# A change to a kernel

A Trainium2 kernel in raw Bass. Each change is traced through the code before it is run; then its result is given, and at the end why.

## The inputs

From the reference program:

~~~python
kernel_name = 'mk_metaformer_d1_conv_nhwc256_r2_0e5ce5'
~~~

The reference program's inputs, by name, type and shape:

~~~text
x: float32 [1, 192, 192, 128]
L0_conv_l_pair: float32 [1, 192, 192, 128]
L0_conv_protein_pair: float32 [1, 192, 192, 128]
L0_conv_inter_pair: float32 [1, 192, 192, 128]
L0_conv_z_mask: float32 [1, 192, 192]
L0_conv_ln_g: float32 [128]
L0_conv_ln_b: float32 [128]
L0_conv_lnc_g: float32 [64]
L0_conv_lnc_b: float32 [64]
L0_conv_Wg1: float32 [128, 64]
L0_conv_bg1: float32 [64]
L0_conv_Wg2: float32 [128, 64]
L0_conv_bg2: float32 [64]
L0_conv_Wg3: float32 [128, 64]
L0_conv_bg3: float32 [64]
L0_conv_W1: float32 [128, 64]
L0_conv_b1: float32 [64]
L0_conv_W2: float32 [128, 64]
L0_conv_b2: float32 [64]
L0_conv_W3: float32 [128, 64]
L0_conv_b3: float32 [64]
L0_conv_Wend: float32 [128, 128]
L0_conv_bend: float32 [128]
L0_conv_Wsum: float32 [64, 128]
L0_conv_bsum: float32 [128]
L0_ffn_Wr: float32 [128, 8]
L0_ffn_br: float32 [8]
L0_ffn_W1: float32 [8, 128, 256]
L0_ffn_b1: float32 [8, 256]
L0_ffn_W2: float32 [8, 256, 128]
L0_ffn_b2: float32 [8, 128]
L0_ffn_gamma: float32 [128]
L0_ffn_beta: float32 [128]
~~~

## The kernel

This version passes the check below. Parts that the changes do not touch are left out, as marked.

~~~python
from contextlib import ExitStack
import concourse.bass as bass
from concourse import mybir
F32 = mybir.dt.float32
F32R = mybir.dt.float32r
I32 = mybir.dt.int32
ALU = mybir.AluOpType
ACT = mybir.ActivationFunctionType
AX = mybir.AxisListType
P = 128
N = 192
CH = 128
HID = 64
# ... lines 14 to 21 left out
NCG = HID // CC
# ... lines 23 to 32 left out
def need(eng, sem, value):
    if isinstance(value, int) and value <= 0:
        return
    eng.wait_ge(sem, value)
# ... lines 37 to 43 left out
def load_tiles(eng, dst, src, n, sem, tiles=(0, TPB)):
# ... lines 45 to 72 left out
def ln_step(nc, dve, step, stepped, before, stats, work, channels, mulv, addv, rstd, shift, plus=0.0):
# ... lines 74 to 79 left out
        ins = v.tensor_tensor(work[:, 0:2, :].rearrange("p k w -> p w k"), stats[:, :, 1:3], stats[:, :, 4:6], ALU.add)
    elif step == 1:
        ins = v.tensor_tensor(diff, stats[:, :, 1], stats[:, :, 4], ALU.subtract)
    elif step == 2:
        ins = v.scalar_tensor_tensor(sq, diff, 0.25 * mulv, diff, ALU.mult, ALU.mult)
    elif step == 3:
        ins = v.scalar_tensor_tensor(var, m2, mulv / channels, sq, ALU.mult, ALU.add)
    elif step == 4:
        ins = v.tensor_scalar(var, var, addv, None, ALU.add)
    elif step < 5 + RSQRT_STEPS:
        ins = rsqrt_step(v, step - 5, y, t, var)
    else:
        ins = v.scalar_tensor_tensor(shift, mean2, -0.5, y, ALU.mult, ALU.mult)
# ... lines 93 to 102 left out
    of = stats[:, lo:hi].rearrange("p k w s -> p (k w) s")
# ... lines 104 to 106 left out
        ins = v.tensor_tensor(work[:, 0:2, lo:hi, :].rearrange("p q k w -> p (k w) q"), of[:, :, 1:3], of[:, :, 4:6], ALU.add)
    elif step == 1:
        ins = v.tensor_tensor(diff, of[:, :, 1], of[:, :, 4], ALU.subtract)
    elif step == 2:
        ins = v.scalar_tensor_tensor(sq, diff, 0.25, diff, ALU.mult, ALU.mult)
# ... lines 112 to 115 left out
        ins = v.tensor_scalar(var, var, EPS5, None, ALU.add)
    elif step < 5 + RSQRT_STEPS:
        ins = rsqrt_step(v, step - 5, y, t, var)
    else:
        ins = v.scalar_tensor_tensor(shift, mean2, -0.5, y, ALU.mult, ALU.mult)
    ins.then_inc(stepped, 1)
def setup_parts(nc, d, s, ctx, ps):
    sb = lambda name, shape, dt=F32: ctx.enter_context(nc.sbuf_tensor(name, shape, dt))
    sem = lambda name: ctx.enter_context(nc.semaphore(name))
# ... lines 125 to 129 left out
    foldc = sb("foldc", [HID, P])
# ... lines 131 to 139 left out
    row = lambda ap: ap.rearrange("(o c) -> o c", o=1)
# ... lines 141 to 144 left out
    for off, w, b in gate_order:
        loads += [(w_raw[:, off:off + HID], d[w]), (bias_row[:, off:off + HID], row(d[b]))]
    more_loads = [(zm_low[:], d["zm"][0:P, :]), (zm_high[:], d["zm"][P:N, :])]
    for h in range(2):
        half = slice(HID * h, HID * h + HID)
        more_loads += [(lnc_g[half, :], col(d["lnc_g"])), (lnc_b[half, :], col(d["lnc_b"])), (ws_raw[half, :], d["Wsum"])]
# ... lines 151 to 157 left out
    def gpsimd(pool):
        for dst, src in more_loads:
            pool.dma_start(dst, src).then_inc(more_loaded, 16)
        nc.gpsimd.memset(s["ident"][:], 0.0).then_inc(ident_made, 1)
        pool.wait_ge(ident_made, 1)
        nc.gpsimd.affine_select(out=s["ident"][:], in_=s["ident"][:], compare_op=ALU.not_equal, fill=1.0,
# ... lines 164 to 166 left out
        nc.gpsimd.memset(s["ws2"][:], 0.0).then_inc(const_made, 1)
    def vector_first(dve):
# ... lines 169 to 176 left out
        v.tensor_scalar(foldc[:], zeros[0:HID, :], lnc_b[0:HID, 0:1], 1.0 / HID, ALU.add, ALU.mult).then_inc(folds_made, 1)
        chain.link(v.tensor_scalar(bias_row[:, 0:512], bias_row[:, 0:512], 1.0 / CH, None, ALU.mult))
        v.tensor_scalar(bias_row[:, 512:640], bias_row[:, 512:640], 1.0 / HID, None, ALU.mult).then_inc(folds_made, 1)
    def vector(dve):
# ... lines 181 to 184 left out
        for h in range(2):
            half = slice(HID * h, HID * h + HID)
            v.scalar_tensor_tensor(s["ws2"][half, CH * h:CH * h + CH], ws_raw[half, :], lnc_g[half, 0:1],
                                   ps[half, 1, 0:CH], ALU.mult, ALU.add)
# ... lines 189 to 195 left out
    def tensor(pe):
        pe.wait_ge(ident_made, 2)
        pe.wait_ge(more_loaded, 16 * len(more_loads))
        ident = s["ident"]
        for bank, cols in ((2, slice(0, P)), (3, slice(P, N)), (4, slice(64, N))):
            m = cols.stop - cols.start
            nc.tensor.transpose(ps[0:m, bank, 0:P], zm_low[:, cols], ident[:])
            nc.tensor.transpose(ps[0:m, bank, P:N], zm_high[:, cols], ident[0:64, 0:64]).then_inc(zm_turned, 1)
# ... lines 204 to 207 left out
        nc.tensor.matmul(ps[:, 1, 0:CH], foldc[:], ws_raw[0:HID, :], start=True, stop=False)
# ... lines 209 to 250 left out
    tiles = stats.shape[1]
# ... lines 252 to 256 left out
        ins = v.tensor_tensor(work[:, 0:2, 0:tiles].rearrange("p q w -> p w q"), stats[:, :, 1:3], stats[:, :, 4:6], ALU.add)
    elif step == 1:
        ins = v.tensor_tensor(diff, stats[:, :, 1], stats[:, :, 4], ALU.subtract)
    elif step == 2:
        ins = v.scalar_tensor_tensor(sq, diff, 0.25, diff, ALU.mult, ALU.mult)
    elif step == 3:
        ins = v.scalar_tensor_tensor(var, m2, 1.0 / CH, sq, ALU.mult, ALU.add)
# ... lines 264 to 267 left out
        ins = rsqrt_step(v, step - 5, y, t, var)
    elif step == LN_STEPS - 1:
        ins = v.scalar_tensor_tensor(shift, mean2, -0.5, y, ALU.mult, ALU.mult)
# ... lines 271 to 283 left out
def operand_loads(bufs, d, name, g, a_lo, a_hi):
    lo, hi = CC * a_lo, CC * a_hi
    high = lambda rows, k: d["s_high"][rows, NCG * k + g, lo:hi]
    to = lambda rows=slice(0, P), shift=0: bufs[name][rows, lo + shift:hi + shift]
    both, first, second = slice(0, P), slice(0, 64), slice(64, P)
# ... lines 289 to 297 left out
def project_phase(nc, d, s):
    with ExitStack() as ctx:
        sb = lambda name, shape, dt=F32: ctx.enter_context(nc.sbuf_tensor(name, shape, dt))
        sem = lambda name: ctx.enter_context(nc.semaphore(name))
# ... lines 302 to 310 left out
        sig = sb("sig_a", [P, 2, 2 * 3 * HID])
        ip_prod = sb("ip_prod", [P, 4, 4 * HID])
        low_out = [sb("low_ab", [P, 3 * NCG, LOW * CC]), sb("low_pp", [P, NCG, LOW * CC]), sb("low_lp", [P, NCG, LOW * CC])]
        high_out = [sb("high_ab", [P, 3 * NCG, HIGH * CC]), sb("high_pp", [P, NCG, HIGH * CC]), sb("high_lp", [P, NCG, HIGH * CC])]
        psT = ctx.enter_context(nc.psum_tensor("psT_a", [P, 2, 512], F32))
        psZ = ctx.enter_context(nc.psum_tensor("psZ_a", [P, 3, 2, 512], F32))
# ... lines 317 to 321 left out
        turned, copied, projected = sem("turned"), sem("copied"), sem("projected")
        gated, masked, multiplied = sem("gated"), sem("masked"), sem("multiplied")
        stored = [sem("stored_ab"), sem("stored_pp"), sem("stored_lp")]
        stored_xT = [sem(f"stored_xT_{k}") for k in range(len(CHUNKS))]
        setup = setup_parts(nc, d, s, ctx, psZ[:].rearrange("p a b c -> p (a b) c"))
        setup_sync, setup_scalar, setup_gpsimd, setup_vector_first, setup_vector, setup_tensor, mask_made = setup
        block = ctx.enter_context(nc.Block())
# ... lines 329 to 345 left out
        def _(sp):
# ... lines 347 to 363 left out
            def store_xT(n, k):
                lo, hi = CHUNKS[k]
                sp.wait_ge(copied, NG_A * n + hi // 2)
# ... lines 367 to 426 left out
        def _(act):
            def op(x, r, b):
                return nc.scalar.activation(x, x, ACT.Identity, bias=b, scale=r)
            def copy_turned(n, count, grp):
                i, g, t0, size = grp
                act.wait_ge(turned, NG_A * n + count + 1)
                need(act, projected, NG_A * n + count - 1)
                if i == 0:
                    for k, (lo, _) in enumerate(CHUNKS):
                        if t0 == lo:
                            need(act, stored_xT[k], 16 * (n + count // NG_A))
                nc.scalar.copy(turned_x(count, i, t0, size), psT[:, count % 2, 0:size * P]).then_inc(copied, 1)
            def body(n, last):
                for G, (i, g, t0, size) in enumerate(GROUPS_A):
# ... lines 441 to 446 left out
                    if i == 0:
                        z = psZ[:, G % 3, :, 3 * HID:6 * HID]
                    else:
                        z = psZ[:, G % 3, 0, :].rearrange("p (t c) -> p t c", t=size)[:, :, HID:2 * HID]
                    need(act, multiplied, NG_A * n + G - 1)
                    nc.scalar.activation(sig[:, G % 2, 0:size * k * HID].rearrange("p (t c) -> p t c", t=size),
                                         z, ACT.Sigmoid).then_inc(gated, 1)
# ... lines 454 to 459 left out
        def _(pool):
# ... lines 461 to 472 left out
            def body(n, last):
                for G, (i, g, t0, size) in enumerate(GROUPS_A):
                    norm(wait, op, normed_pool, n, G, pool_tiles, last)
                    if i == 0:
                        pool.wait_ge(gated, NG_A * n + G + 1)
                        gates = sig[:, G % 2, 0:size * 3 * HID].rearrange("p (t c) -> p t c", t=size)
                        zm = s["mask"][:, bass.ds(TPB * n + t0, size)].unsqueeze(2).broadcast_to([P, size, 3 * HID])
# ... lines 480 to 492 left out
        def _(pe):
            setup_tensor(pe)
            w = s["w_all"]
            pair1 = w[:, 0:6 * HID].rearrange("p (q k c) -> p q k c", q=2, k=3)
            rhs = [w[:, 0:6 * HID], pair1[:, :, 1, :], pair1[:, :, 0, :], pair1[:, :, 0, :]]
            def turn(n, count, grp):
# ... lines 499 to 501 left out
                need(pe, copied, NG_A * n + count - 1)
                for j in range(size):
                    ins = nc.tensor.transpose(psT[:, count % 2, j * P:j * P + P], tiles_in[i][:, t0 + j, :], s["ident"][:])
                ins.then_inc(turned, 1)
            def body(n, last):
                for G, (i, g, t0, size) in enumerate(GROUPS_A):
# ... lines 508 to 510 left out
                    pe.wait_ge(copied, NG_A * n + G + 1)
                    need(pe, multiplied, NG_A * n + G - 2)
                    for j in range(size):
                        out = psZ[:, G % 3, j, 0:6 * HID] if i == 0 else psZ[:, G % 3, 0, j * P:j * P + P]
# ... lines 515 to 520 left out
        def _(dve):
# ... lines 522 to 545 left out
            def body(n, last):
                for G, (i, g, t0, size) in enumerate(GROUPS_A):
# ... lines 548 to 559 left out
                    else:
                        dve.wait_ge(gated, NG_A * n + G + 1)
                    if g == 0 and i < 3:
                        need(dve, stored[i], 48 * n)
                    if i == 0 and g % 2 == 0:
                        need(dve, q_made, QG * (n - 1) + g // 2 + 1)
                    if i == 3:
                        need(dve, q_made, QG * n + g - 3)
# ... lines 568 to 571 left out
                    if i == 0:
                        z = psZ[:, G % 3, :, :]
                        gate = gate[:, 0:size * 3 * HID].rearrange("p (t c) -> p t c", t=size)
                        v.tensor_tensor(out, z[:, :, 0:3 * HID].rearrange("p t (g c) -> p t g c", c=CC),
                                        gate.rearrange("p t (g c) -> p t g c", c=CC), ALU.mult).then_inc(multiplied, 1)
                    else:
                        z = psZ[:, G % 3, 0, :].rearrange("p (t c) -> p t c", t=size)[:, :, 0:HID]
                        gate = gate[:, 0:size * HID].rearrange("p (t c) -> p t c", t=size)
# ... lines 580 to 609 left out
def triangle_phase(nc, d, s):
    with ExitStack() as ctx:
        sb = lambda name, shape, dt=F32: ctx.enter_context(nc.sbuf_tensor(name, shape, dt))
        sem = lambda name: ctx.enter_context(nc.semaphore(name))
# ... lines 614 to 617 left out
        row = lambda par, name, a, c, count=P: flats[par][:, OPERAND_AT[name] + CC * a:OPERAND_AT[name] + CC * (a + count)].rearrange(
            "p (a c) -> p a c", c=CC)[:, :, c]
# ... lines 620 to 622 left out
        psT = ctx.enter_context(nc.psum_tensor("psT_b", [P, 2, 2, 512], F32))
        psO = ctx.enter_context(nc.psum_tensor("psO_b", [P, 4, 512], F32))
        loaded = s["operands_loaded"]
        turned, copied, summed, taken = sem("turned_b"), sem("copied_b"), sem("summed_b"), sem("taken_b")
        packed_act, packed_pool, packed_dve = sem("packed_act"), sem("packed_pool"), sem("packed_dve")
        moved = sem("moved_b")
        block = ctx.enter_context(nc.Block())
# ... lines 630 to 633 left out
        def may_pack(eng, Q):
# ... lines 635 to 637 left out
            need(eng, summed, 2 * (Q - 1))
        def pair_of(operand, Q, rows=slice(0, P)):
# ... lines 640 to 659 left out
        def _(pe):
            ident = s["ident"]
            def turn(Q):
# ... lines 663 to 666 left out
                need(pe, copied, Q - 1)
                wide, high = psT[:, Q % 2, 0, 0:2 * N], psT[:, Q % 2, 1, 0:2 * N]
                ends = lambda ap: ap.rearrange("p (e j) -> p e j", e=2)[:, :, P:N]
                for half, a in ((wide, 0), (high, P)):
                    for e in range(2):
                        nc.tensor.transpose(half[:, N * e:N * e + P], row(par, "ab1_low", a, 2 * q + e), ident[:])
                    ins = nc.tensor.transpose(ends(half), row(par, "ab1_high", a, 2 * q), ident[:])
                ins.then_inc(turned, 1)
            def sides(Q, e):
                return [(sta[:, Q % 2, e, :], mov[:, Q % 2, e, :]) for sta, mov in ((ab1T, pp_now), (lp_now, ab2_now), (sta_now, mov_now))]
            turn(0)
            for Q in range(PAIRS_B):
                pe.wait_ge(copied, Q + 1)
                pe.wait_ge(packed_act, Q + 1)
                pe.wait_ge(packed_pool, Q + 1)
                pe.wait_ge(packed_dve, Q + 1)
                for e in range(2):
                    C = 2 * Q + e
                    need(pe, taken, 2 * (C - 3))
                    for k, (sta, mov) in enumerate(sides(Q, e)):
                        nc.tensor.matmul(psO[:, C % 4, 0:N], sta[:, 0:P], mov, start=(k == 0), stop=(k == 2))
                    if e == 0 and Q + 1 < PAIRS_B:
                        turn(Q + 1)
                for e in range(2):
                    C = 2 * Q + e
                    for k, (sta, mov) in enumerate(sides(Q, e)):
                        for h in range(2):
                            ins = nc.tensor.matmul(psO[64 * h:64 * h + 64, C % 4, N:N + N // 2], sta[:, P:N], high_half(mov, h),
                                                   start=(k == 0), stop=(k == 2))
                    ins.then_inc(summed, 1)
        @block.scalar
        def _(act):
            def move_odd(Q):
                g, par, q = place(Q)
                if q == 0:
                    act.wait_ge(loaded[par], 16 * N_LOADS * (g // 2 + 2 - par))
                nc.scalar.copy(row(par, "ab1_high", 0, 2 * q, N)[64:P], row(par, "ab1_high", 0, 2 * q + 1, N)[0:64]
                               ).then_inc(moved, 1)
            move_odd(0)
            for Q in range(PAIRS_B):
                may_pack(act, Q)
                nc.scalar.copy(pp_now[:, Q % 2], pair_of(pp_low, Q)).then_inc(packed_act, 1)
                act.wait_ge(turned, Q + 1)
                nc.scalar.copy(ab1T[:, Q % 2].rearrange("p e j -> p (e j)"), psT[:, Q % 2, 0, 0:2 * N])
                nc.scalar.copy(sta_now[0:64, Q % 2].rearrange("p e j -> p (e j)"), psT[0:64, Q % 2, 1, 0:2 * N]).then_inc(copied, 1)
                if Q + 1 < PAIRS_B:
                    move_odd(Q + 1)
        @block.gpsimd
        def _(pool):
            for Q in range(PAIRS_B):
                may_pack(pool, Q)
                nc.gpsimd.tensor_copy(lp_now[:, Q % 2], pair_of(lp_low, Q))
                nc.gpsimd.tensor_copy(mov_now[:, Q % 2], pair_of(mov_high, Q)).then_inc(packed_pool, 1)
        @block.vector
        def _(dve):
            tri = s["tri"][:].rearrange("p (n u) c -> p n u c", u=TPB)
            def pack(Q):
                may_pack(dve, Q)
                nc.vector.tensor_copy(ab2_now[:, Q % 2], pair_of(ab2_low, Q))
                nc.vector.tensor_copy(sta_now[64:P, Q % 2], pair_of(sta_high, Q, slice(64, P))).then_inc(packed_dve, 1)
            def add(tiles, part):
                nc.vector.tensor_tensor(tiles, part, tiles, ALU.add).then_inc(taken, 1)
            pack(0)
            for C in range(HID):
                if C % 2 == 0 and C // 2 + 1 < PAIRS_B:
                    pack(C // 2 + 1)
                dve.wait_ge(summed, C + 1)
                src = psO[:, C % 4, :]
                add(tri[:, :, 0:LOW, C], src[:, 0:N].rearrange("p (n u) -> p n u", u=LOW))
                add(tri[:, :, LOW:TPB, C], src[:, N:N + N // 2].rearrange("p (n u) -> p n u", u=HIGH))
PAIRS = TPB // 2
CHUNK_OF = [k for k, (lo, hi) in enumerate(CHUNKS) for _ in range(lo, hi)]
CHAIN_STEPS_C = LN_STEPS + 2
STEPS_C = [[] for _ in range(PAIRS)]
FIRST_STEPS_C = [[] for _ in range(PAIRS)]
for _step in range(CHAIN_STEPS_C):
    STEPS_C[1 + max(0, _step - 1) // 2].append(_step)
    FIRST_STEPS_C[6 + _step // 7].append(_step)
def mix_phase(nc, d, s):
    with ExitStack() as ctx:
        sb = lambda name, shape, dt=F32: ctx.enter_context(nc.sbuf_tensor(name, shape, dt))
        sem = lambda name: ctx.enter_context(nc.semaphore(name))
        x_in, xT_in = mix_buffers(s)
        x2 = sb("x2_c", [P, 2, TPB, CH])
        coefs = sb("coefs_c", [P, 2, 2, KINDS_C, TPB])
        coef_t, coef_2 = coefs[:, :, :, TRI_KIND, :], coefs[:, :, :, X2_KIND, :]
        tri_n = sb("tri_n", [P, 4, 2, HID])
        triT, gate, y = sb("triT_c", [P, 2, P]), sb("end_gate", [P, 2, 2, CH]), sb("y_c", [P, 2, 2, CH])
        stats = sb("stats_c", [P, 2, KINDS_C, TPB, 6])
        stats_t, stats_x = stats[:, :, TRI_KIND], stats[:, :, X2_KIND]
        work = sb("work_c", [P, 6, KINDS_C, TPB])
        psT = ctx.enter_context(nc.psum_tensor("psT_c", [P, 2, 512], F32))
        psZ = ctx.enter_context(nc.psum_tensor("psZ_c", [P, 2, 512], F32))
        psW = ctx.enter_context(nc.psum_tensor("psW_c", [P, 2, 512], F32))
        chunk_sems = lambda name: [sem(f"{name}_{k}") for k in range(len(CHUNKS))]
        loaded_x = s["loaded_x"]
        stored = [chunk_sems(f"stored_x2{par}") for par in range(2)]
        tri_normed_pool, turned, copied, projected, gated, tri_projected = (
            sem(k) for k in ("tri_normed_pool", "turned_c", "copied_c", "projected_c", "gated_c", "tri_projected"))
        tri_normed_act = sem("tri_normed_act")
        statted_t, statted_x, pool_passed = sem("statted_t"), sem("statted_x"), sem("pool_passed_c")
        stepped, shifted_t, coefst_ready, coefs2_ready = (
            sem(k) for k in ("coefs_stepped_c", "shifted_t", "coefst_ready", "coefs2_ready"))
        y_made, x2_made, routed = sem("y_made"), sem("x2_made"), s["routed"]
        block = ctx.enter_context(nc.Block())
        ROUTE_FROM = 10
        def all_pairs(slot, tail=0):
            for m in range(NBLK // 2):
                for par in range(2):
                    for j in range(PAIRS):
                        slot(m, par, j)
            for j in range(tail):
                slot(NBLK // 2, j // PAIRS, j % PAIRS)
        def there(m, par):
            return not isinstance(m, int) or 0 <= 2 * m + par < NBLK
        def after(m, par, j, k):
            if j + k >= PAIRS:
                m, par, j = (m, 1, j - PAIRS) if par == 0 else (m + 1, 0, j - PAIRS)
            return (m, par, j + k) if there(m, par) else None
        def next_block(m, par):
            return (m, 1) if par == 0 else (m + 1, 0)
        def last_block(m, par):
            return (m, 0) if par == 1 else (m - 1, 1)
        def to_measure(m, par, j):
            if isinstance(m, int) and (m, par) == (0, 0):
                block = (0, 1) if j < PAIRS // 2 else (1, 0)
                return [block + (2 * j % PAIRS + i,) for i in range(2)]
            return [(m + 1, par, j)] if there(m + 1, par) else []
        @block.sync
        def _(sp):
            def slot(m, par, j):
                n = 2 * m + par
                for k, (lo, hi) in enumerate(CHUNKS):
                    if j == hi // 2 - 1:
                        if there(m + 1, par):
                            sp.wait_ge(projected, PAIRS * n + hi // 2)
                            load_turned(sp, d, s, n + 2, k)
                        sp.wait_ge(x2_made, PAIRS * n + hi // 2)
                        sp.dma_start(d["s_x2"][bass.ds(n, 1), :, lo * CH:hi * CH].rearrange("o p c -> (o p) c"),
                                     x2[:, par, lo:hi, :].rearrange("p t c -> p (t c)")).then_inc(stored[par][k], 16)
                        if there(m + 1, par):
                            load_tiles(sp, x_in[:, par], d["x"], n + 2, loaded_x[par][k], (lo, hi))
            all_pairs(slot)
            for par in range(2):
                for k in range(len(CHUNKS)):
                    sp.wait_ge(stored[par][k], 16 * NBLK // 2)
        def norm_tri(wait, op, sem_out, m, par, j, which):
            n, t = 2 * m + par, 2 * j + which
            if j == 0:
                wait(coefst_ready, n + 1)
            if not isinstance(m, int) or PAIRS * n + j > 3:
                wait(turned, PAIRS * n + j - 3)
            op(tri_n[:, j % 4, which, :], s["tri"][:, bass.ds(TPB * n + t, 1), :].rearrange("p o c -> p (o c)"),
               coef_t[:, par, 0, t:t + 1], coef_t[:, par, 1, t:t + 1]).then_inc(sem_out, 1)
        @block.scalar
        def _(act):
            def op(out, x, r, b):
                return nc.scalar.activation(out, x, ACT.Identity, bias=b, scale=r)
            def copy_turned(m, par, j):
                c = PAIRS * (2 * m + par) + j
                act.wait_ge(turned, c + 1)
                need(act, tri_projected, c - 1)
                nc.scalar.copy(triT[:, j % 2, :], psT[:, j % 2, 0:P]).then_inc(copied, 1)
            def slot(m, par, j):
                c = PAIRS * (2 * m + par) + j
                three, one = after(m, par, j, 3), after(m, par, j, 1)
                if three:
                    norm_tri(act.wait_ge, op, tri_normed_act, *three, 0)
                if one:
                    copy_turned(*one)
                act.wait_ge(projected, c + 1)
                need(act, y_made, c - 1)
                nc.scalar.activation(gate[:, j % 2], psZ[:, j % 2, 0:2 * CH].rearrange("p (t c) -> p t c", t=2),
                                     ACT.Sigmoid).then_inc(gated, 1)
            for j in range(3):
                norm_tri(act.wait_ge, op, tri_normed_act, 0, 0, j, 0)
            copy_turned(0, 0, 0)
            all_pairs(slot)
        @block.gpsimd
        def _(pool):
            def op(out, x, r, b):
                return nc.gpsimd.tensor_scalar(out, x, r, b, ALU.mult, ALU.add)
            def wait(sem, value):
                wait_by_event(pool, sem, value, pool_passed)
            def slot(m, par, j):
                n = 2 * m + par
                three = after(m, par, j, 3)
                if three:
                    norm_tri(wait, op, tri_normed_pool, *three, 1)
                k = CHUNK_OF[2 * j]
                pool.wait_ge(y_made, PAIRS * n + j + 1)
                if 2 * j == CHUNKS[k][0]:
                    need(pool, stored[par][k], 16 * m)
                    pool.wait_ge(loaded_x[par][k], 16 * CHUNK_DMAS[k] * (m + 1))
                if not isinstance(m, int) or m > 0:
                    pool.wait_ge(routed, PAIRS * (n - 2) + j + 1)
                nc.gpsimd.tensor_tensor(x2[:, par, 2 * j:2 * j + 2, :], y[:, j % 2], x_in[:, par, 2 * j:2 * j + 2, :],
                                        ALU.add).then_inc(x2_made, 1)
            for j in range(3):
                norm_tri(wait, op, tri_normed_pool, 0, 0, j, 1)
            all_pairs(slot)
        @block.tensor
        def _(pe):
            w_end = s["w_all"][:, 6 * HID:6 * HID + CH]
            def turn(m, par, j):
                c = PAIRS * (2 * m + par) + j
                need(pe, copied, c - 1)
                pe.wait_ge(tri_normed_act, c + 1)
                pe.wait_ge(tri_normed_pool, c + 1)
                nc.tensor.transpose(psT[:, j % 2, 0:P], tri_n[:, j % 4].rearrange("p t c -> p (t c)"), s["ident"][:]
                                    ).then_inc(turned, 1)
            def slot(m, par, j):
                n = 2 * m + par
                c = PAIRS * n + j
                if there(m, par):
                    one = after(m, par, j, 1)
                    if one:
                        turn(*one)
                    k = CHUNK_OF[2 * j]
                    if 2 * j == CHUNKS[k][0]:
                        pe.wait_ge(s["loaded_xT"][par][k], 16 * (m + 1))
                    need(pe, gated, c - 1)
                    for i in range(2):
                        ins = nc.tensor.matmul(psZ[:, j % 2, CH * i:CH * i + CH], xT_in[:, par, 2 * j + i, :], w_end,
                                               start=True, stop=True)
# ... lines 892 to 899 stand in the diff
                    (rm, rpar), pair = (m - 1, par), j + PAIRS - ROUTE_FROM
                if there(rm, rpar):
                    if pair == 0:
                        pe.wait_ge(coefs2_ready, 2 * rm + rpar + 1)
                    if pair % 2 == 1:
                        ends = isinstance(rm, int) and 2 * rm + rpar == NBLK - 1 and pair == PAIRS - 1
                        for k in range(4):
                            t = 2 * pair - 2 + k
                            ins = nc.tensor.matmul(s["psR"][32 * k:32 * k + 1, 0:CH], coef_2[:, rpar, 0, t:t + 1], x2[:, rpar, t, :],
                                                   start=False, stop=ends)
                        ins.then_inc(routed, 2)
            nc.tensor.matmul(s["psR"][:, 0:CH], s["ones"][0:HID, :], s["ws2"][0:HID, CH:2 * CH], start=True, stop=False)
            turn(0, 0, 0)
            all_pairs(slot, PAIRS + ROUTE_FROM)
        @block.vector
        def _(dve):
            v = nc.vector
            chain_steps = LN_STEPS + 2
            def stats_tri(m, par, j):
                n = 2 * m + par
                for t in (2 * j, 2 * j + 1):
                    ins = v.bn_stats(stats_t[:, par, t, :], s["tri"][:, bass.ds(TPB * n + t, 1), :].rearrange("p o c -> p (o c)"))
                if j == PAIRS - 1:
                    ins.then_inc(statted_t, 1)
            def coef_step(m, par, step):
                n = 2 * m + par
                before = LN_STEPS * n
                tri_there, x2_there = there(m, par), there(m - 1, par)
                now = coefs[:, par]
                if step < LN_STEPS:
                    if step == 0:
                        if tri_there:
                            dve.wait_ge(statted_t, n + 1)
                        if x2_there:
                            dve.wait_ge(statted_x, n - 1)
                            need(dve, routed, PAIRS * (n - 3) + 2)
                    ln_pair_step(nc, dve, step, stepped, before, stats[:, par], work, (HID if tri_there else 0, CH if x2_there else 0), now)
                elif step == LN_STEPS:
                    dve.wait_ge(stepped, before + LN_STEPS)
                    if tri_there:
                        v.tensor_scalar(now[:, 1, TRI_KIND, :], now[:, 1, TRI_KIND, :], 1.0, None, ALU.add).then_inc(shifted_t, 1)
                    if x2_there:
                        v.tensor_copy(s["coef_2"][:, :, bass.ds(TPB * (n - 2), TPB)], coef_2[:, par]).then_inc(coefs2_ready, 1)
                elif tri_there:
                    dve.wait_ge(shifted_t, n + 1)
                    zm = s["mask"][:, bass.ds(TPB * n, TPB)].unsqueeze(1).broadcast_to([P, 2, TPB])
                    v.tensor_tensor(coef_t[:, par], coef_t[:, par], zm, ALU.mult).then_inc(coefst_ready, 1)
            def stats_x2(m, par, j):
                n = 2 * m + par
                dve.wait_ge(x2_made, PAIRS * n + j + 1)
                for t in (2 * j, 2 * j + 1):
                    ins = v.bn_stats(stats_x[:, par, t, :], x2[:, par, t, :])
                if j == PAIRS - 1:
                    ins.then_inc(statted_x, 1)
            def slot(m, par, j):
                n = 2 * m + par
                now, ahead, behind = there(m, par), there(*next_block(m, par)), there(*last_block(m, par))
                steps = FIRST_STEPS_C[j] if (m, par) == (0, 0) else STEPS_C[j]
                for part in range(max(len(steps), 4)):
                    if (ahead or behind) and part < len(steps):
                        coef_step(*next_block(m, par), steps[part])
                    if part == 1 and now:
                        c = PAIRS * n + j
                        dve.wait_ge(tri_projected, c + 1)
                        dve.wait_ge(gated, c + 1)
                        need(dve, x2_made, c - 1)
                        v.tensor_tensor(y[:, j % 2], psW[:, j % 2, 0:2 * CH].rearrange("p (t c) -> p t c", t=2),
                                        gate[:, j % 2], ALU.mult).then_inc(y_made, 1)
                    if part == 2:
                        if j > 0 and now:
                            stats_x2(m, par, j - 1)
                        if j == 0 and behind:
                            stats_x2(*last_block(m, par), PAIRS - 1)
                    if part == 3:
                        for pair in to_measure(m, par, j):
                            stats_tri(*pair)
            for j in range(PAIRS):
                stats_tri(0, 0, j)
            for step in range(chain_steps):
                coef_step(0, 0, step)
            all_pairs(slot, ROUTE_FROM)
def load_x2(eng, d, s, n, k):
    lo, hi = CHUNKS[k]
    eng.dma_start(s["x2"][:, lo:hi, :].rearrange("p t c -> p (t c)"),
                  d["s_x2"][bass.ds(n, 1), :, lo * CH:hi * CH].rearrange("o p c -> (o p) c")).then_inc(s["x2_loaded"][k], 16)
def norm_x2(nc, s, n, g, i):
    t = 4 * g + i
    r, b = (s["coef_2"][:, q, bass.ds(TPB * n + t, 1)] for q in range(2))
    ins = nc.vector.tensor_scalar(s["xh_d"][:, g % 2, i, :], s["x2"][:, t, :], r, b, ALU.mult, ALU.add)
    if i == 3:
        ins.then_inc(s["normed_d"], 1)
def route_parts(nc, d, s, sb, sem, psH, psY):
    E = EXPERTS
    wr, br = sb("wr", [CH, E]), sb("br", [1, E])
    shift_sum = sb("shift_sum", [P, 1])
    mean, mean_col = sb("mean_rows", [P, CH]), sb("mean_col", [CH, 1])
    vec = sb("router_rows", [1, 12, E])
    scal = sb("router_scalars", [1, 16])
    sq = sb("router_squares", [1, 3, E, E])
    pick = sb("router_picks", [1, 2, E])
    pick_v = sb("router_pick_v", [1, 2, E])
    pick_col, pick_w, b2_weights = sb("pick_col", [E, 2]), sb("pick_w", [E, 2]), sb("b2_weights", [E, P])
    chosen, w_pair = sb("chosen", [1, 2], I32), sb("w_pair", [1, 2])
    chosen_f, val = sb("chosen_f", [1, 2]), sb("chosen_val", [1, 2])
    w_col = sb("w_col", [P, 2])
    w2_raw = sb("w2_raw", [P, NCHUNK, CH])
    b1_all, b2_all = sb("b1_all", [E, FF]), sb("b2_all", [E, CH])
    loaded, below_made, own, own_a = sem("route_loaded"), sem("below_made"), sem("dve_own_r"), sem("act_exp")
    biases_loaded = sem("biases_loaded")
    summed_shift, mean_made, turned, mean_kept, logits = (
        sem(k) for k in ("summed_shift", "mean_made", "mean_turned", "mean_kept", "logits"))
    max_made, probs_ready, gap_made, picks_made, chosen_made = (
        sem(k) for k in ("max_made", "probs_ready", "gap_made", "picks_made", "chosen_made"))
    w1_loaded, w2_loaded = ([sem(f"{name}_loaded_{k}") for k in range(2)] for name in ("w1", "w2"))
    weights_made, weights_spread, picks_turned, picks_kept, w_col_made = (
        sem(k) for k in ("weights_made", "weights_spread", "picks_turned", "picks_kept", "w_col_made"))
    b1_summed, b2_weighted, b2_summed, gelu_ready = (sem(k) for k in ("b1_summed", "b2_weighted", "b2_summed", "gelu_ready"))
    affine_loaded, w1_made, w2_made, b1_made, b2_made = (sem(k) for k in ("affine_loaded", "w1_made", "w2_made", "b1_made", "b2_made"))
    below = sq[:, 2]
    half_of = lambda k: slice(k * FF // P, (k + 1) * FF // P)
    def load_expert(eng, k):
        eng.wait_ge(chosen_made, 1)
        at = bass.ds(eng.value_load(chosen[0:1, k:k + 1], min_val=0, max_val=E - 1), 1)
        eng.dma_start(s["w1"][:, k * FF:(k + 1) * FF], d["W1e"][at].rearrange("o c f -> (o c) f")).then_inc(w1_loaded[k], 16)
        eng.dma_start(w2_raw[:, half_of(k), :], d["W2e"][at].rearrange("o (c p) d -> p (o c) d", p=P)).then_inc(w2_loaded[k], 16)
    def sync(sp):
        sp.dma_start(wr[:], d["Wr"]).then_inc(loaded, 16)
        sp.dma_start(br[:], d["br"].rearrange("(o e) -> o e", o=1)).then_inc(loaded, 16)
        for k in range(len(CHUNKS)):
            load_x2(sp, d, s, 0, k)
        sp.dma_start(b1_all[:], d["b1e"]).then_inc(biases_loaded, 16)
        sp.dma_start(b2_all[:], d["b2e"]).then_inc(biases_loaded, 16)
        for k in ("gamma", "beta"):
            sp.dma_start(s[k][:], d[k].rearrange("(o c) -> o c", o=1).broadcast_to([P, CH])).then_inc(affine_loaded, 16)
        load_expert(sp, 0)
    def scalar(act):
        act.wait_ge(max_made, 1)
        nc.scalar.activation(vec[:, 0], psH[0:1, 1, 0:E], ACT.Exp, bias=scal[:, 0:1], accum_out=scal[:, 1:2]).then_inc(own_a, 1)
        act.wait_ge(probs_ready, 1)
        nc.scalar.activation(vec[:, 3], vec[:, 2], ACT.Exp, bias=scal[:, 3:4], accum_out=scal[:, 4:5]).then_inc(own_a, 1)
        load_expert(act, 1)
        act.wait_ge(gap_made, 1)
        nc.scalar.activation(scal[:, 6:7], scal[:, 5:6], ACT.Exp).then_inc(own_a, 1)
    def gpsimd(pool):
        nc.gpsimd.memset(below, 1.0).then_inc(below_made, 1)
        pool.wait_ge(below_made, 1)
        nc.gpsimd.affine_select(out=below, in_=below, compare_op=ALU.is_gt, fill=0.0, base=0,
                                pattern=[[1, E], [-1, E]], channel_multiplier=0).then_inc(below_made, 1)
        pool.wait_ge(w_col_made, 1)
        for k in range(2):
# ... lines 1050 to 1128 left out
    def split_weights(dve, k):
        v = nc.vector
        cols = slice(k * FF, (k + 1) * FF)
# ... lines 1132 to 1176 left out
def ffn_phase(nc, d, s):
    with ExitStack() as ctx:
        sb = lambda name, shape, dt=F32: ctx.enter_context(nc.sbuf_tensor(name, shape, dt))
        sem = lambda name: ctx.enter_context(nc.semaphore(name))
# ... lines 1181 to 1187 left out
        psT = ctx.enter_context(nc.psum_tensor("psT_d", [P, 2, 512], F32))
        psH = ctx.enter_context(nc.psum_tensor("psH_d", [P, NCHUNK, 512], F32))
        psY = [ctx.enter_context(nc.psum_tensor("psY_d", [P, 512], F32)), s["psR"]]
# ... lines 1191 to 1193 left out
        turned, copied, raised, gelued, lowered = (sem(f"{k}_d") for k in ("turned", "copied", "raised", "gelued", "lowered"))
# ... lines 1195 to 1198 left out
        block = ctx.enter_context(nc.Block())
# ... lines 1200 to 1238 left out
        def _(act):
            def op(out, x, r, b):
                return nc.scalar.activation(out, x, ACT.Identity, bias=b, scale=r)
            def copy_turned(G):
                act.wait_ge(turned, G + 1)
                need(act, raised, NCHUNK * (G - 1))
                nc.scalar.copy(xT_high[:, G % 2, :], psT[:, G % 2, :]).then_inc(copied, 1)
# ... lines 1246 to 1249 left out
            for S in range(LAST_D + 1):
                if S < SLOTS_D:
                    for f in range(NCHUNK):
                        act.wait_ge(raised, NCHUNK * S + f + 1)
                        if f == 0:
                            need(act, lowered, S - 1)
# ... lines 1256 to 1258 left out
                for G in SCALED_IN.get(S, []):
                    chain_done(act, G)
                    need(act, final, G - U_RING + 1)
                    scale_op(op, G, range(2) if G in HALVED_D else range(4), u_made)
        @block.tensor
        def _(pe):
            def turn(G):
                pe.wait_ge(normed, G + 1)
                need(pe, split, G - 1)
                for i in range(4):
                    ins = nc.tensor.transpose(psT[:, G % 2, i * P:i * P + P], xh[:, G % 2, i, :], s["ident"][:])
                ins.then_inc(turned, 1)
            def lower(G):
                pe.wait_ge(gelued, NCHUNK * (G + 1))
                need(pe, v_made, G - 1)
# ... lines 1274 to 1282 left out
            for G in range(SLOTS_D):
                pe.wait_ge(copied, G + 1)
                pe.wait_ge(split, G + 1)
                for f in range(NCHUNK):
                    if G == 0:
                        pe.wait_ge(route["w1_made"], 2 + 2 * (f * P // FF))
                    need(pe, gelued, NCHUNK * (G - 1) + f + 1)
# ... lines 1290 to 1302 left out
        def _(pool):
# ... lines 1304 to 1307 left out
            def times_gamma(G):
                if G in SECOND_D:
                    chain_done(pool, G)
                    need(pool, final, G - U_RING + 1)
# ... lines 1312 to 1317 left out
            def add_rows(G):
# ... lines 1319 to 1321 left out
                need(pool, v_made, G - 2)
# ... lines 1323 to 1325 left out
                need(pool, final, G - 2 * NG + 1)
# ... lines 1327 to 1336 left out
        def _(dve):
            v = nc.vector
            def norm(G, i):
                n, par, g = place(G)
                if i == 0:
# ... lines 1342 to 1344 left out
                    need(dve, turned, G - 1)
                    need(dve, xb_made, G - 1)
                norm_x2(nc, s, n, g, i)
            def split_low(G):
                dve.wait_ge(copied, G + 1)
                need(dve, raised, NCHUNK * (G - 1))
                v.tensor_tensor(xT_low[:, G % 2, :], psT[:, G % 2, :], xT_high[:, G % 2, :].bitcast(F32), ALU.subtract
# ... lines 1352 to 1359 left out
            def coef_step(c, step):
                first, end = CHAINS_D[c]
                n, par, g = place(first)
                tiles = slice(4 * g, 4 * (g + end - first))
                if step == 0:
                    dve.wait_ge(statted, end)
                    need(dve, stepped, LN_STEPS * c)
                    need(dve, scaled, NG * (n - 1))
                ln_step(nc, dve, step, stepped, LN_STEPS * c, stats[:, tiles], work[:, :, tiles], CH, 1.0, EPS5,
                        coef[:, par, 0, tiles], coef[:, par, 1, tiles])
            def add_residual(G):
# ... lines 1371 to 1373 left out
                need(dve, scaled, G - 2 * NG + 1)
                v.tensor_tensor(vv[:, par, 4 * g:4 * g + 4, :], psY[G % 2][:].rearrange("p (t c) -> p t c", t=4), xb[:, G % 3],
                                ALU.add).then_inc(v_made, 1)
            def scale_late(G):
                chain_done(dve, G)
                need(dve, final, G - U_RING + 1)
                scale_op(lambda out, x, r, b: v.tensor_scalar(out, x, r, b, ALU.mult, ALU.add), G, range(2, 4), u_made_dve)
            def finish(G):
# ... lines 1382 to 1384 left out
                if 4 * g == CHUNKS[k][0]:
                    need(dve, stored[k], 16 * CHUNK_DMAS[k] * n)
                tiles = slice(4 * g, 4 * g + 4)
# ... lines 1388 to 1427 left out
def metaformer_kernel(nc, x, l_pair, protein_pair, inter_pair, z_mask, ln_g, ln_b, lnc_g, lnc_b, Wg1, bg1, Wg2, bg2,
# ... lines 1429 to 1439 left out
    with ExitStack() as ctx:
        s = {}
        for name, shape in (("ident", [P, P]), ("ones", [P, P]), ("w_all", [P, 6 * HID + CH]), ("ws2", [P, 2 * CH]),
# ... lines 1443 to 1445 left out
            s[name] = ctx.enter_context(nc.sbuf_tensor(name, shape, F32))
        for name in ("w1_high", "w1_low"):
            s[name] = ctx.enter_context(nc.sbuf_tensor(name, [P, 2 * FF], F32R))
        s["x2_loaded"] = [ctx.enter_context(nc.semaphore(f"loaded_d_{k}")) for k in range(len(CHUNKS))]
        s["normed_d"], s["routed"] = (ctx.enter_context(nc.semaphore(k)) for k in ("normed_d", "routed"))
        chunk_sems = lambda name: [ctx.enter_context(nc.semaphore(f"{name}_{k}")) for k in range(len(CHUNKS))]
        s["loaded_x"] = [chunk_sems(f"loaded_xc{par}") for par in range(2)]
        s["loaded_xT"] = [chunk_sems(f"loaded_xT{par}") for par in range(2)]
        s["operands_loaded"] = [ctx.enter_context(nc.semaphore(f"loaded_{k}")) for k in ("even", "odd")]
        s["shared"] = ctx.enter_context(nc.sbuf_tensor("shared", [P, SPARE + len(PASSES) * TPB * CH], F32))
        s["operands"] = operand_views(s["shared"])
        s["x2"], s["xh_d"] = ffn_inputs(s)
        with nc.sbuf_tensor("tri", [P, NBLK * TPB, HID], F32) as tri:
# ... lines 1459 to 1461 left out
            s["psR"] = ctx.enter_context(nc.psum_tensor("psR", [P, 512], F32))
# ... lines 1463 to 1483 left out
~~~

## The check

Each version is built for the chip and then run in the instruction-level simulator with its race detector on. The run must end, and the outputs must be finite and agree with the reference within bounds. A version can fail by a data race, a semaphore race, a deadlock, NaN or inf, wrong values, a read of memory that it has not written, or a refusal by the build. The simulator fills memory that was never written with NaN and refuses most reads of bytes that still belong to an earlier tile.

## Change 1, to the kernel above

~~~diff
--- before.py
+++ after.py
@@ -892,8 +892,11 @@
                     ins.then_inc(projected, 1)
                     pe.wait_ge(copied, c + 1)
                     need(pe, y_made, c - 1)
-                    nc.tensor.matmul(psW[:, j % 2, 0:2 * CH], triT[:, j % 2, :], s["ws2"][:], start=True, stop=True
-                                     ).then_inc(tri_projected, 1)
+                    for h in range(2):
+                        half = slice(HID * h, HID * h + HID)
+                        ins = nc.tensor.matmul(psW[:, j % 2, CH * h:CH * h + CH], triT[half, j % 2, :],
+                                               s["ws2"][half, CH * h:CH * h + CH], start=True, stop=True)
+                    ins.then_inc(tri_projected, 1)
                 if j >= ROUTE_FROM:
                     (rm, rpar), pair = last_block(m, par), j - ROUTE_FROM
                 else:
~~~

### Trace

1. The diff has one hunk, in the tensor `slot` of `mix_phase`. The single matmul `psW[:, j % 2, 0:2*CH]` from `triT[:, j % 2, :]` (K=128) and `s["ws2"][:]` becomes two matmuls, h=0 and h=1. Each contracts partitions `half` (0:64, then 64:128), reads `ws2[half, CH*h:CH*h+CH]` and writes 128 columns of the same bank `psW[:, j % 2]`. One `tri_projected` increment moves to the second matmul. No buffer or semaphore is new.

2. Is the arithmetic the same? `norm_tri` writes `tri_n[:, j % 4, which, :]` for tile 2j+which. The transpose of `"p t c -> p (t c)"` puts tile 2j on partitions 0-63 and tile 2j+1 on 64-127. `ws2` is zeroed by `memset(s["ws2"][:], 0.0)`, and only `ws2[half, CH*h:CH*h+CH]` is then filled in the printed lines. The matrix is therefore block diagonal. Old columns 0:128 summed rows 0:64 plus 64 zero products, and columns 128:256 summed rows 64:128. The new pair drops only zero products, so the values match.

3. Are the shapes and start partitions legal? The stationary operand is [64, 128] and the moving operand [64, 128], both starting at the same partition, 0 or 64. The output starts at partition 0 and takes 512 bytes at byte 0 or 512 of a 2 KiB bank. Row positions 0 and 64 are allowed. All operands are fp32, as before.

4. Does the second `start=True` damage the first result? It clears written bits over the bank, not data. Nothing accumulates afterwards, since both matmuls also have `stop=True`. The vector engine reads data written by finished single-matmul groups. The result of h=0 survives.

5. Semaphore counts follow. At c=0 the PE waits `copied` >= 1, then issues h=0 and h=1, and `tri_projected` becomes 1. At c=5 (j=5, bank 1) it waits `copied` >= 6 and `y_made` >= 4, so the DVE has finished pair 3, the earlier user of bank 1. The last pair raises the count to its number plus one. The consumer waits `tri_projected, c + 1`. One increment per pair remains, so neither a deadlock nor an ambiguous wait follows.

6. Does the increment on h=1 cover h=0? The Trainium skill's TensorE page says matmuls complete in program order, and that one increment on the last tile's matmul is sound, even for concurrent tiles. The read by `v.tensor_tensor(y...)` is ordered behind both. ACT's overwrite of `triT[:, j % 2]` waits for `tri_projected` through `need(act, tri_projected, c - 1)`, so that reuse is covered too.

7. Are the two PE writes themselves separated? h=0 uses array rows 0-63 and h=1 uses rows 64-127, two row tiles of one tiling mode. The page on TensorE says matmuls in distinct row groups run concurrently, starting about 4 ns apart. Both outputs cover PSUM partitions 0-127 of bank `j % 2`, hence all four quadrants. At c=0 both hit bank 0, columns 0:128 and 128:256; at c=1 both hit bank 1. The PSUM page of the Trainium skill states that different row tiles may not access one bank at the same time, that software must synchronise them, and that disjoint columns still collide: error 1004 at four or more fp32 columns. Here there are 128. No wait stands between the two calls. Completing in order does not keep their streaming apart, so step 6 does not close this.

8. Do neighbouring matmuls form another such pair? The old matmul used all 128 rows and could not overlap another row tile. The `psZ` pair contracts the full `xT_in` partition range, so its two writes to one bank share all row groups. The four routed matmuls also contract 128 rows and differ by column quadrant. The initial `psR` matmul uses rows 0:64 alone. In the printed `mix_phase` the changed pair is the only one with two row tiles in one bank.

9. Weighing: values, written bits, shapes and semaphore counts hold. The remaining fault is the unsynchronised pair of row-tile writes into one `psW` bank, met at the first pair and at every later one. The forecast is a PSUM bank conflict, reported as a data race. The doubt is whether the simulator's detector models overlap inside TensorE or takes queue order as enough; in the latter case the version passes.

Verdict before the run: it fails with a data race (chance of passing: 42 in 100).

### Result

The version failed with a data race.

~~~text
PsumBankConflict: PSUM bank conflict (core 0): PE WRITE(psW_c) and the earlier PE WRITE(psW_c) both use PSUM bank 5, partitions 0-31, and nothing orders them: the earlier instruction is PE instruction #3088 and engine PE is only synchronized with PE instructions through #3084. PSUM collision: two Tensor Engine matmuls from different row tiles (stationary operands at SBUF partitions 0 and 64, tiling mode 64x128) write the same PSUM bank quadrant (partitions 0-127 and 0-127) without ordering. The PE array runs different row tiles of one tiling mode concurrently; on trn2 this is NRT error 1004 (PSUM_COLLISION) at 4 or more fp32 columns per matmul and silently wrong sums at 1-2 columns.
Prior Instruction I-15733 :  PE Matmult wait:S[copied_c]>=1 out=[dt.float32@psW_c_set:[[1024, 128], [1, 128]]] in=[dt.float32@ws2_set:[[256, 64], [1, 128]], dt.float32@triT_c_set:[[256, 64], [1, 128]]] start_tensor_calc=True stop_tensor_calc=True tile_size=(64, 128) tile_position=(0, 0) 
Current Instruction I-15734 :  PE Matmult out=[dt.float32@psW_c_set+128:[[1024, 128], [1, 128]]] in=[dt.float32@ws2_set+16512:[[256, 64], [1, 128]], dt.float32@triT_c_set+16384:[[256, 64], [1, 128]]] start_tensor_calc=True stop_tensor_calc=True tile_size=(64, 128) tile_position=(64, 0)  update:S[tri_projected]++1
~~~

## Trying a fix

Step 7 found this fault: #3088, with stationary rows from partition 0, and the current matmul, rows from 64, share `psW` bank 5 with no completion wait between. A repair must order h=1 after h=0; seven printed banks leave no room for four `psW` banks.

~~~diff
--- before.py
+++ after.py
@@ -769,4 +769,5 @@
             sem(k) for k in ("coefs_stepped_c", "shifted_t", "coefst_ready", "coefs2_ready"))
         y_made, x2_made, routed = sem("y_made"), sem("x2_made"), s["routed"]
+        low_projected = sem("low_projected")
         block = ctx.enter_context(nc.Block())
         ROUTE_FROM = 10
@@ -897,4 +898,7 @@
                         ins = nc.tensor.matmul(psW[:, j % 2, CH * h:CH * h + CH], triT[half, j % 2, :],
                                                s["ws2"][half, CH * h:CH * h + CH], start=True, stop=True)
+                        if h == 0:
+                            ins.then_inc(low_projected, 1)
+                            pe.wait_ge(low_projected, c + 1)
                     ins.then_inc(tri_projected, 1)
                 if j >= ROUTE_FROM:
~~~

The h=0 matmul of pair c raises `low_projected` to c + 1 on completion, and h=1 cannot start before that count. Every earlier increment comes from the same queue, and every later one follows the wait, so the count is unambiguous. h=0 needs nothing from h=1, so no deadlock arises. Reuse of a bank two pairs later is ordered through `y_made`. The remaining risk is the extra semaphore's allocation or a second fault hidden behind the first; both seem small. Chance of passing: 91 in 100.

The patched version passed the check.

The run confirms that `low_projected` orders h=1 after h=0 within each pair; the patched version was not run on a chip. The patch cures the fault and keeps both half-height matmuls, giving up their overlap in the array. A repair need not order h=1 after h=0, and keeping their banks apart does not take four `psW` banks: two would do with h choosing the bank and j % 2 the columns, if PE waited for `y_made` to reach c before writing pair c. That layout was not run.

## Why change 1 failed

The deciding rule is in the message and in the Trainium skill's PSUM page: matmuls from different row tiles of one tiling mode must not write one bank quadrant at once, disjoint columns included, and software must order them. Before the change one matmul contracted all 128 rows, so each pair had a single row tile. On a chip the page's measured outcome at this width is error 1004.

The trace in hindsight. Step 7 decided it, and it rightly refused to let the completion order of step 6 stand for separation. Step 2 rested partly on left-out setup lines for how `ws2` is filled. The result settles the doubt of step 9: for matmuls from different row tiles of one tiling mode that write one PSUM bank quadrant, the detector does not take queue order as enough. The failing run stopped at the first pair, before any routed matmul, and so tested step 8's claim that the other matmuls are clear only in part; the patched version, which leaves their operands and outputs unchanged, passed the check.

To carry over. Where matmuls use different row tiles of one tiling mode, as after a split of a full-height matmul along its contraction, check that any two of them that write the same PSUM bank and 32-partition quadrant are ordered by a completion wait or an explicit drain; disjoint columns and in-order completion do not suffice.
